# A change to a kernel

A Trainium2 kernel in Tile for eight cores. Each change is traced through the code before it is run; then its result is given, and at the end why.

## The inputs

From the reference program:

~~~python
kernel_name = 'mk_perceiver_d1_seqx_r4_47a45c'
~~~

The reference program's inputs, by name, type and shape, before any split over the cores:

~~~text
x: bfloat16 [16, 64, 256]
ctx_1024: bfloat16 [16, 256, 256]
L0_xattn_Wq: bfloat16 [256, 256]
L0_xattn_bq: bfloat16 [256]
L0_xattn_Wk: bfloat16 [256, 256]
L0_xattn_bk: bfloat16 [256]
L0_xattn_Wv: bfloat16 [256, 256]
L0_xattn_bv: bfloat16 [256]
L0_xattn_Wo: bfloat16 [256, 256]
L0_xattn_bo: bfloat16 [256]
L0_attn_W_qkv: bfloat16 [768, 256]
L0_attn_b_qkv: bfloat16 [768]
L0_attn_W_lat: bfloat16 [16, 16]
L0_attn_b_lat: bfloat16 [16]
L0_attn_W_proj: bfloat16 [256, 256]
L0_attn_b_proj: bfloat16 [256]
L0_ffn_router_w: bfloat16 [256, 8]
L0_ffn_router_b: bfloat16 [8]
L0_ffn_expert_up: bfloat16 [8, 1024, 256]
L0_ffn_expert_down: bfloat16 [8, 256, 1024]
~~~

## The kernel

This version passes the check below.

~~~python
import numpy as np
import ml_dtypes
import concourse.bass as bass
import concourse.tile as tile
from concourse import mybir
BF = mybir.dt.bfloat16
F32 = mybir.dt.float32
ACT = mybir.ActivationFunctionType
ALU = mybir.AluOpType
AX = mybir.AxisListType
NK = 256.0
EPS = 1e-5
NP = 3
MS, MA = 36.57, 0.4286
def input_shard_spec():
    ax = ("core_a", "core_b", "hbm")
    return {"x": (ax, None, None), "ctx_1024": (ax, None, None)}
def _window_counts():
    s, w = 64, 7
    half = w // 2
    cnt = np.zeros((s, s), np.float64)
    for i in range(s):
        a, b = max(0, i - half), min(s, i + half + 1)
        for k in range(a, b):
            cnt[i, k] += 1
        pad = w - (b - a)
        if pad > 0:
            cnt[i, s - 1 if a == 0 else 0] += pad
    return cnt
def _consts():
    bf = ml_dtypes.bfloat16
    p = np.arange(128)
    parts = {}
    parts["ident"] = np.eye(128)
    e = np.zeros((128, 2, 128))
    for c in range(2):
        e[p % 32 == c, c, :] = -1.0
    parts["E"] = e.reshape(128, 256)
    e3 = np.zeros((128, 8, 64))
    e3[np.arange(8), np.arange(8), :] = -1.0
    parts["E3"] = e3.reshape(128, 512)
    q = np.arange(64)
    isel = np.zeros((2, 64, 2, 64))
    isel[:, q, :, q] = 1.0
    parts["isel"] = isel.reshape(128, 128)
    cnt = _window_counts()
    lm = np.where(cnt > 0, np.log(np.maximum(cnt, 1)), -30000.0)
    hi = lm.astype(bf).astype(np.float64)
    lo = np.where(cnt > 0, lm - hi, 0.0)
    parts["lm"] = np.tile(np.concatenate([hi, lo], 0), (1, 2))
    parts["bm"] = (p[:, None] // 16 == np.arange(8)[None, :]).astype(np.float64)
    off, cols, o = {}, [], 0
    for k, v in parts.items():
        off[k] = o
        o += v.shape[1]
        cols.append(v)
    off["ident"] = 0
    cb = np.concatenate(cols, 1).astype(np.float32).astype(bf)
    cf = np.zeros((128, 4), np.float32)
    cf[:, 0] = np.where((p // 16) % 2 == 0, 0.25, 0.0)
    cf[:, 1] = np.where((p // 16) % 2 == 1, 0.25, 0.0)
    return cb, off, cf
def kernel(tc, ins, outs):
    nc = tc.nc
    v, a, pe, gp = nc.vector, nc.scalar, nc.tensor, nc.gpsimd
    out = outs[0]
    cb_np, off, cf_np = _consts()
    cb_d = nc.inline_tensor(cb_np, name="cb_const")
    cf_d = nc.inline_tensor(cf_np, name="cf_const")
    with tc.sbuf_pool(name="w", bufs=1) as wp, tc.sbuf_pool(name="t", bufs=2) as tp, \
            tc.psum_pool(name="big", bufs=5) as bigp, tc.psum_pool(name="sm", bufs=2) as smp, \
            tc.psum_pool(name="res", bufs=1) as resp:
        def big(shape, dt=F32):
            return bigp.tile(shape, dt, tag="big", name="big")
        def sm(shape, dt=F32):
            return smp.tile(shape, dt, tag="sm", name="sm")
        x_sb = wp.tile([128, 256], BF, name="x_sb")
        nc.sync.dma_start(out=x_sb[:], in_=ins["x"].rearrange("b s d -> (b s) d"))
        ctxT = wp.tile([128, 2, 512], BF, name="ctxT")
        nc.sync.dma_start_transpose(out=ctxT[:], in_=ins["ctx_1024"].rearrange("b s d -> (b s) d"))
        def loadw(name, key, eng, n=2):
            t = wp.tile([128, n, 256], BF, name=name)
            src = ins[key] if key else ins["ctx_1024"].rearrange("b s d -> (b s) d")
            eng.dma_start(out=t[:], in_=src.rearrange("(c p) d -> p c d", p=128))
            return t
        cb = wp.tile([128, cb_np.shape[1]], BF, name="cb")
        cf = wp.tile([128, 4], F32, name="cf")
        bqr = wp.tile([1, 256], BF, name="bqr")
        nc.scalar.dma_start(out=cb[:, 0:128], in_=cb_d[:, 0:128])
        wq = loadw("wq", "L0_xattn_Wq", nc.scalar)
        wk = loadw("wk", "L0_xattn_Wk", nc.scalar)
        nc.sync.dma_start(out=cf[:], in_=cf_d[:, :])
        nc.sync.dma_start(out=bqr[:], in_=ins["L0_xattn_bq"][:].unsqueeze(0))
        wv = loadw("wv", "L0_xattn_Wv", nc.sync)
        wqkv = loadw("wqkv", "L0_attn_W_qkv", nc.sync, 6)
        nc.sync.dma_start(out=cb[:, 128:], in_=cb_d[:, 128:])
        wo = wp.tile([128, 2, 256], BF, name="wo")
        for r in range(2):
            nc.sync.dma_start(out=wo[:, r, :], in_=ins["L0_xattn_Wo"].rearrange("(x r d) n -> r x d n", r=2, d=16)[r])
        ones = wp.tile([128, 256], BF, name="ones")
        v.memset(ones[:], 1.0)
        rows = wp.tile([128, 10, 256], BF, name="rows")
        v.memset(rows[:], 0.0)
        mhalf = wp.tile([128, 1], F32, name="mhalf")
        v.memset(mhalf[:], -0.5)
        ecst = wp.tile([128, 8], F32, name="ecst")
        v.memset(ecst[:], float(np.e))
        warm = wp.tile([128, 1], F32, name="warm")
        warm2 = wp.tile([128, 1], F32, name="warm2")
        gp.tensor_tensor(out=warm2[:], in0=ecst[:, 0:1], in1=mhalf[:], op=ALU.pow)
        def spin(ps, n):
            w = ps.shape[-1]
            for _ in range(n):
                pe.matmul(ps, lhsT=ones[:, 0:128], rhs=ones[:, 0:w], start=True, stop=True)
        wprojT = wp.tile([128, 2, 256], BF, name="wprojT")
        nc.sync.dma_start_transpose(out=wprojT[:], in_=ins["L0_attn_W_proj"][:, :])
        upT, dnT = [], []
        for e in range(8):
            u = wp.tile([128, 2, 1024], BF, name=f"up{e}")
            nc.sync.dma_start_transpose(out=u[:], in_=ins["L0_ffn_expert_up"][e])
            d = wp.tile([128, 8, 256], BF, name=f"dn{e}")
            nc.sync.dma_start_transpose(out=d[:], in_=ins["L0_ffn_expert_down"][e])
            upT.append(u)
            dnT.append(d)
        ident = cb[:, off["ident"]:off["ident"] + 128]
        E = cb[:, off["E"]:off["E"] + 256].rearrange("p (c k) -> p c k", c=2)
        E3 = cb[:, off["E3"]:off["E3"] + 512].rearrange("p (x k) -> p x k", x=8)
        isel = cb[:, off["isel"]:off["isel"] + 128]
        lm = cb[:, off["lm"]:off["lm"] + 128]
        bm = cb[:, off["bm"]:off["bm"] + 8]
        def layernorm(src, name):
            st = tp.tile([128, 6], F32, tag="st", name="st")
            v.bn_stats(out=st[:], in_=src)
            mv = tp.tile([128, 2], F32, tag="mv", name="mv")
            v.bn_aggr(out=mv[:], in_=st[:])
            ve = tp.tile([128, 1], F32, tag="ve", name="ve")
            v.tensor_scalar(out=ve[:], in0=mv[:, 1:2], scalar1=EPS, scalar2=None, op0=ALU.add)
            rs = tp.tile([128, 1], F32, tag="rs", name="rs")
            gp.tensor_tensor(out=rs[:], in0=ve[:], in1=mhalf[:], op=ALU.pow)
            xh = tp.tile([128, 256], BF, tag="xh", name="xh")
            v.tensor_scalar(out=xh[:], in0=src, scalar1=mv[:, 0:1], scalar2=rs[:], op0=ALU.subtract, op1=ALU.mult)
            ps = sm([128, 2, 128], BF)
            for c in range(2):
                pe.transpose(ps[:, c, :], xh[:, c * 128:(c + 1) * 128], ident)
            xT = wp.tile([128, 2, 128], BF, name=name)
            v.tensor_copy(out=xT[:], in_=ps[:])
            return xT
        order = tc.manual_schedule(engines={mybir.EngineType.PE, mybir.EngineType.Activation, mybir.EngineType.DVE, mybir.EngineType.Pool})
        order.__enter__()
        a.activation(warm[:], ones[:, 0:1], ACT.Relu)
        def wait_warm(n):
            idle = resp.tile([128, 512], F32, tag="res", name="res")
            spin(idle[:, 0:256], n)
        wait_warm(16)
        xT1 = layernorm(x_sb[:], "xT1")
        wait_warm(2)
        R = {k: i for i, k in enumerate(["bl", "bv", "bo", "aq", "ak", "av", "bp", "kl", "vl", "rb"])}
        gp.dma_start(out=rows[0:1, R["bv"], :], in_=ins["L0_xattn_bv"][:].unsqueeze(0))
        gp.dma_start(out=rows[0:1, R["aq"]:R["aq"] + 3, :], in_=ins["L0_attn_b_qkv"][:].rearrange("(a c d) -> a c d", a=1, c=3))
        gp.dma_start(out=rows[0:1, R["bl"], 0:128].rearrange("p (h d) -> p h d", d=16), in_=ins["L0_attn_b_lat"][:].unsqueeze(0).unsqueeze(0).to_broadcast([1, 8, 16]))
        wl = wp.tile([128, 16], BF, name="wl")
        gp.dma_start(out=wl[:], in_=ins["L0_attn_W_lat"][:, :].unsqueeze(0).to_broadcast([8, 16, 16]))
        for k, key in (("bo", "L0_xattn_bo"), ("bp", "L0_attn_b_proj")):
            gp.dma_start(out=rows[0:1, R[k], :], in_=ins[key][:].unsqueeze(0))
        gp.dma_start(out=rows[0:1, R["rb"], 0:8], in_=ins["L0_ffn_router_b"][:].unsqueeze(0))
        rw = wp.tile([128, 2, 8], BF, name="rw")
        gp.dma_start(out=rw[:], in_=ins["L0_ffn_router_w"].rearrange("(c p) e -> p c e", p=128))
        def row(k):
            return rows[:, R[k], :]
        def q_project(xT, wt, bias, name):
            ps = sm([128, 2, 128])
            for c in range(2):
                for kc in range(2):
                    pe.matmul(ps[:, c, :], lhsT=wt(kc, c), rhs=xT[:, kc, :], start=kc == 0, stop=False)
                pe.matmul(ps[:, c, :], lhsT=bias[:, c * 128:(c + 1) * 128], rhs=ones[0:bias.shape[0], 0:128], start=False, stop=True)
            q = wp.tile([128, 2, 2, 2, 64], BF, name=name)
            src = ps[:].rearrange("p c (b q) -> p c b q", b=2)
            v.tensor_scalar(out=q[:, :, :, 0, :], in0=src, scalar1=cf[:, 0:1], scalar2=None, op0=ALU.mult)
            a.activation(q[:, :, :, 1, :], src, ACT.Copy, scale=cf[:, 1:2])
            return q
        kps = []
        def key_scores(c):
            kps.append(big([128, 512]))
            for kc in range(2):
                pe.matmul(kps[c][:], lhsT=wk[:, kc, c * 128:(c + 1) * 128], rhs=ctxT[:, kc, :], start=kc == 0, stop=kc == 1)
        cs = tp.tile([128, 2, 2], F32, name="cs")
        junk = tp.tile([128, 256], BF, name="junk")
        for c in range(2):
            for b in range(2):
                a.activation(junk[:], ctxT[:, c, b * 256:(b + 1) * 256], ACT.Copy, scale=-1.0 / NK, accum_out=cs[:, c, b:b + 1])
        key_scores(0)
        q1 = q_project(xT1, lambda kc, c: wq[:, kc, c * 128:(c + 1) * 128], bqr[:], "q1")
        key_scores(1)
        csb = tp.tile([128, 2, 2], BF, name="csb")
        v.tensor_copy(out=csb[:], in_=cs[:])
        mk_ps = sm([128, 2, 2])
        for c in range(2):
            for kc in range(2):
                pe.matmul(mk_ps[:, c, :], lhsT=wk[:, kc, c * 128:(c + 1) * 128], rhs=csb[:, kc, :], start=kc == 0, stop=kc == 1)
        mk = tp.tile([128, 2, 2], F32, name="mk")
        v.tensor_copy(out=mk[:], in_=mk_ps[:])
        kT = wp.tile([128, 2, 512], BF, name="kT")
        a.activation(kT[:, 0, 0:256], kps[0][:, 0:256], ACT.Identity, bias=mk[:, 0, 0:1])
        v.tensor_scalar(out=kT[:, 1, 0:256], in0=kps[1][:, 0:256], scalar1=mk[:, 1, 0:1], scalar2=None, op0=ALU.add)
        a.activation(kT[:, 0, 256:512], kps[0][:, 256:512], ACT.Identity, bias=mk[:, 0, 1:2])
        a.activation(kT[:, 1, 256:512], kps[1][:, 256:512], ACT.Identity, bias=mk[:, 1, 1:2])
        thl = [wp.tile([128, 4, 32], BF, name=f"thl{b}") for b in range(2)]
        low = [wp.tile([128, 4, 2], F32, name=f"low{b}") for b in range(2)]
        for b in range(2):
            gp.memset(thl[b][:], 0.0)
        def tau(b):
            return thl[b][:, :, 0:2]
        def small(tag):
            return tp.tile([128, 4, 2], F32, tag=tag, name=tag)
        mx = [wp.tile([128, 4, 2], F32, name=f"mx{b}") for b in range(2)]
        def plain_scores(b, gs, bank=big):
            pss = [bank([128, 2, 256]) for g in gs]
            for c in range(2):
                for g, ps in zip(gs, pss):
                    sl = slice(32 * g, 32 * g + 32)
                    pe.matmul(ps[:, c, :], lhsT=q1[sl, c, b, :, :], rhs=kT[sl, c, b * 256:(b + 1) * 256], start=True, stop=True,
                              tile_position=(32 * g, 0))
            return pss
        def row_max(b, g, ps):
            v.tensor_reduce(out=mx[b][:, g, :], in_=ps[:], axis=AX.X, op=ALU.max)
        def first_tau(b):
            dn, nu = small("dn"), small("nu")
            yield v.tensor_scalar(out=dn[:], in0=mx[b][:], scalar1=MS, scalar2=4.0, op0=ALU.mult, op1=ALU.add)
            v.scalar_tensor_tensor(out=nu[:], in0=mx[b][:], scalar=1.0 / MS, in1=mx[b][:], op0=ALU.subtract, op1=ALU.mult)
            yield v.reciprocal(out=dn[:], in_=dn[:])
            v.tensor_scalar(out=low[b][:], in0=mx[b][:], scalar1=-1.0, scalar2=-1.0 / NK, op0=ALU.add, op1=ALU.max)
            yield v.scalar_tensor_tensor(out=nu[:], in0=nu[:], scalar=MA * MS, in1=dn[:], op0=ALU.mult, op1=ALU.mult)
            yield v.tensor_tensor(out=tau(b), in0=nu[:], in1=low[b][:], op=ALU.max)
        tauT = [None, None]
        def tau_rows(b):
            ps = resp.tile([128, 128], BF, tag="res", name="res")
            pe.transpose(ps[:], thl[b][:].rearrange("p g r -> p (g r)"), ident)
            return ps
        def spread_rows(b, ps):
            tauT[b] = tp.tile([128, 128], BF, tag=f"tauT{b}", name="tauT")
            v.tensor_copy(out=tauT[b][:], in_=ps[:])
        def spread_tau(b):
            spread_rows(b, tau_rows(b))
        def scores(b):
            pss = [big([128, 2, 2, 128]) for g in range(4)]
            for c in range(2):
                for kc in range(2):
                    k0 = b * 256 + kc * 128
                    for g in range(4):
                        sl = slice(32 * g, 32 * g + 32)
                        pe.matmul(pss[g][:, c, kc, :], lhsT=kT[sl, c, k0:k0 + 128], rhs=q1[sl, c, b, :, :], start=True, stop=False, tile_position=(32 * g, 0))
                    for g in range(4):
                        sl = slice(32 * g, 32 * g + 32)
                        pe.matmul(pss[g][:, c, kc, :], lhsT=E[sl, c, :], rhs=tauT[b][sl, :], start=False, stop=True, tile_position=(32 * g, 0))
            return pss
        def kept(b, g, ps, on_dve=False):
            pt = tp.tile([128, 2, 2, 128], BF, tag=f"pt{b}{g}", name="pt")
            if on_dve:
                v.tensor_scalar(out=pt[:], in0=ps[:], scalar1=0.0, scalar2=None, op0=ALU.max)
            else:
                a.activation(pt[:], ps[:], ACT.Relu)
            return pt
        def support(b, g, pt):
            ct = tp.tile([128, 2, 2, 128], BF, tag=f"ct{b}{g}", name="ct")
            v.tensor_scalar(out=ct[:], in0=pt[:], scalar1=0.0, scalar2=None, op0=ALU.is_gt)
            return ct
        def sums(g, fs, pts):
            for i in range(2):
                for c in range(2):
                    for kc in range(2):
                        pe.matmul(fs[:, i, g, c:c + 1], lhsT=pts[i][:, c, kc, :], rhs=ones[:, 0:1], start=kc == 0, stop=kc == 1)
        def newton(b, fs, p):
            cn, w_, l_, lw = small("cn"), small("w_"), small("l_"), small("lw")
            if p < NP - 2:
                v.tensor_scalar(out=l_[:], in0=tau(b), scalar1=1.0 / NK, scalar2=None, op0=ALU.add)
            yield v.reciprocal(out=cn[:], in_=fs[:, 1])
            yield v.scalar_tensor_tensor(out=w_[:], in0=fs[:, 0], scalar=1.0, in1=cn[:], op0=ALU.subtract, op1=ALU.mult)
            yield v.scalar_tensor_tensor(out=w_[:], in0=w_[:], scalar=1.4 if p == 0 else 1.0, in1=tau(b), op0=ALU.mult, op1=ALU.add)
            yield v.tensor_tensor(out=tau(b), in0=w_[:], in1=low[b][:], op=ALU.max)
            if p < NP - 2:
                v.scalar_tensor_tensor(out=lw[:], in0=fs[:, 0], scalar=1.0, in1=l_[:], op0=ALU.is_ge, op1=ALU.mult)
                yield v.scalar_tensor_tensor(out=low[b][:], in0=lw[:], scalar=-1.0 / NK, in1=low[b][:], op0=ALU.add, op1=ALU.max)
        v17 = wp.tile([128, 4, 16, 17], BF, name="v17")
        gp.memset(v17[:], 1.0)
        def values(b, ps):
            for t in range(2):
                for kc in range(2):
                    pe.matmul(ps[:, t, :], lhsT=ctxT[:, kc, (b * 2 + t) * 128:(b * 2 + t + 1) * 128], rhs=wv[:, kc, :], start=kc == 0, stop=False)
                pe.matmul(ps[:, t, :], lhsT=ones[:, 0:128], rhs=row("bv"), start=False, stop=True)
            def move():
                a.copy(out=v17[:, b * 2:b * 2 + 2, :, 0:16], in_=ps[:].rearrange("p t (h d) -> p t h d", d=16))
            return move
        wlx = tp.tile([128, 8, 16], BF, name="wlx")
        gp.tensor_tensor(out=wlx[:], in0=wl[:].unsqueeze(1).to_broadcast([128, 8, 16]), in1=bm.unsqueeze(2).to_broadcast([128, 8, 16]), op=ALU.mult)
        bd = wp.tile([128, 128], BF, name="bd")
        wT = wp.tile([128, 2, 768], BF, name="wT")
        def lat_blocks():
            bd_ps = sm([128, 128], BF)
            pe.transpose(bd_ps[:], wlx[:].rearrange("p h j -> p (h j)"), ident)
            a.copy(out=bd[:], in_=bd_ps[:])
        def fold(kcs, j0, nj, ps):
            for kc in kcs:
                for j in range(nj):
                    pe.matmul(ps[:, kc - kcs[0], j, :], lhsT=wqkv[:, j0 + j, kc * 128:(kc + 1) * 128], rhs=ident if j0 + j < 2 else bd[:], start=True, stop=True)
            def move():
                a.copy(out=wT[:, kcs[0]:kcs[-1] + 1, j0 * 128:(j0 + nj) * 128], in_=ps[:].rearrange("p k j d -> p k (j d)"))
            return move
        def fold_bias(ps):
            for i in range(4):
                src = row("ak" if i < 2 else "av")
                pe.matmul(ps[:, i:i + 1], lhsT=src[:, (i % 2) * 128:(i % 2 + 1) * 128], rhs=ones[:, 0:1], start=True, stop=True)
            col = tp.tile([128, 4], BF, name="col")
            def move():
                a.copy(out=col[:], in_=ps[:, 0:4])
            return move, col
        def fold_bias2(col, i, ps):
            for j in range(2):
                pe.matmul(ps[0:1, j, :], lhsT=col[:, 2 * i + j:2 * i + j + 1], rhs=bd[:], start=True, stop=False)
                pe.matmul(ps[0:1, j, :], lhsT=ones[:, 0:1], rhs=row("bl")[:, 0:128], start=False, stop=True)
            def move():
                a.copy(out=rows[0:1, R["kl"] + i, :], in_=ps[0:1].rearrange("p j d -> p (j d)"))
            return move
        ps0 = plain_scores(0, range(4))
        n1 = plain_scores(1, (0,))
        for g in range(4):
            row_max(0, g, ps0[g])
        values(0, sm([128, 2, 256]))()
        lat_blocks()
        fold((0,), 0, 4, sm([128, 1, 4, 128]))()
        for _ in first_tau(0):
            pass
        spread_tau(0)
        fold((1,), 0, 4, sm([128, 1, 4, 128]))()
        pss = scores(0)
        n1 += plain_scores(1, (1,), sm) + plain_scores(1, (2,), sm) + plain_scores(1, (3,))
        for g in range(4):
            row_max(1, g, n1[g])
        halves = [(p, b) for p in range(NP) for b in range(2)]
        pv = {}
        def values_of(b, g, pts):
            for i in range(2):
                for c in range(2):
                    for kc in range(2):
                        pe.matmul(pv[b][i][:, c * 4 + g, :, :], lhsT=pts[i][:, c, kc, :], rhs=v17[:, b * 2 + kc, 8 * c + 2 * g:8 * c + 2 * g + 2, :],
                                  start=kc == 0, stop=kc == 1)
        oT = [wp.tile([128, 2, 64], BF, name=f"oT{b}") for b in range(2)]
        def cross_out(b):
            cn = tp.tile([128, 8], F32, tag="ocn", name="ocn")
            d_ = tp.tile([128, 8], F32, tag="od", name="od")
            t_ = tp.tile([128, 8, 16], F32, tag="ot", name="ot")
            o1 = tp.tile([128, 8, 16], BF, tag=f"o1{b}", name="o1")
            rr = [(slice(64 * r, 64 * r + 64), [o[64 * r:64 * r + 64, :, r, :] for o in pv[b]]) for r in range(2)]
            for pr, o in rr:
                v.reciprocal(out=cn[pr], in_=o[1][:, :, 16])
            for pr, o in rr:
                v.scalar_tensor_tensor(out=d_[pr], in0=o[0][:, :, 16], scalar=1.0, in1=cn[pr], op0=ALU.subtract, op1=ALU.mult)
            yield
            for pr, o in rr:
                v.tensor_tensor(out=t_[pr], in0=o[1][:, :, 0:16], in1=d_[pr].unsqueeze(2).to_broadcast([64, 8, 16]), op=ALU.mult)
            for pr, o in rr:
                v.tensor_tensor(out=o1[pr], in0=o[0][:, :, 0:16], in1=t_[pr], op=ALU.subtract)
            yield
            ps = big([128, 128], BF) if b == 0 else sm([128, 128], BF)
            pe.transpose(ps[:], o1[:].rearrange("p x d -> p (x d)"), ident)
            v.tensor_copy(out=oT[b][:], in_=ps[:].rearrange("p (r q) -> p r q", r=2))
        bank = [None, None]
        half = [slice(0, 64), slice(64, 128)]
        mask8 = wp.tile([128, 8, 64], BF, name="mask8")
        gp.tensor_copy(out=mask8[:], in_=bm.unsqueeze(2).to_broadcast([128, 8, 64]))
        mxl = [wp.tile([128, 128], BF, name=f"mxl{b}") for b in range(2)]
        vls = [wp.tile([128, 16, 17], BF, name=f"vl{b}") for b in range(2)]
        for b in range(2):
            gp.memset(mxl[b][:], 0.0)
            gp.memset(vls[b][:], 1.0)
        obf = [wp.tile([128, 256], BF, name=f"obf{b}") for b in range(2)]
        every = [wp.tile([128, 8, 256], BF, name=f"every{b}") for b in range(2)]
        def norm(b, name, out):
            pb = half[b]
            src = bank[b][pb, 0:256]
            st = tp.tile([128, 6], F32, tag=f"st{b}", name="st")
            v.bn_stats(out=st[pb], in_=src)
            yield
            mv = tp.tile([128, 2], F32, tag=f"mv{b}", name="mv")
            v.bn_aggr(out=mv[pb], in_=st[pb])
            ve = tp.tile([128, 1], F32, tag=f"ve{b}", name="ve")
            v.tensor_scalar(out=ve[pb], in0=mv[pb, 1:2], scalar1=EPS, scalar2=None, op0=ALU.add)
            rs = tp.tile([128, 1], F32, tag=f"rs{b}", name="rs")
            gp.tensor_tensor(out=rs[pb], in0=ve[pb], in1=mhalf[pb], op=ALU.pow)
            yield
            xh = tp.tile([128, 256], BF, tag=f"xh{b}", name="xh")
            v.tensor_scalar(out=xh[pb], in0=src, scalar1=mv[pb, 0:1], scalar2=rs[pb], op0=ALU.subtract, op1=ALU.mult)
            yield
            ps = sm([128, 2, 64], BF)
            for c in range(2):
                pe.transpose(ps[:, c, :], xh[pb, c * 128:(c + 1) * 128], ident[pb, pb], tile_position=(64 * b, 0))
            xT = wp.tile([128, 2, 64], BF, name=f"{name}{b}")
            v.tensor_copy(out=xT[:], in_=ps[:])
            out.append(xT)
            yield
        def residual(b):
            bank[b] = resp.tile([128, 512], F32, tag="res", name="res") if b == 0 else big([128, 512])
            tok = (0, 64 * b)
            pe.matmul(bank[b][half[b], 0:256], lhsT=ident[:, half[b]], rhs=x_sb[:], start=True, stop=False, tile_position=tok)
            pe.matmul(bank[b][half[b], 0:256], lhsT=ones[:, 0:64], rhs=row("bo"), start=False, stop=False, tile_position=tok)
        def local(b):
            pb = half[b]
            tok = (0, 64 * b)
            res = bank[b][:, 0:256]
            vl = vls[b]
            for r in range(2):
                pe.matmul(res[pb], lhsT=oT[b][:, r, :], rhs=wo[:, r, :], start=False, stop=r == 1, tile_position=tok)
            yield
            got = []
            yield from norm(b, "xT2", got)
            xT = got[0]
            qk = sm([128, 2, 2, 64])
            for i, bias in enumerate(("aq", "kl")):
                for c in range(2):
                    o0 = i * 256 + c * 128
                    for kc in range(2):
                        pe.matmul(qk[:, i, c, :], lhsT=wT[:, kc, o0:o0 + 128], rhs=xT[:, kc, :], start=kc == 0, stop=False)
                    pe.matmul(qk[:, i, c, :], lhsT=row(bias)[:, c * 128:(c + 1) * 128], rhs=ones[:, 0:64], start=False, stop=True)
            q = tp.tile([128, 2, 64], BF, tag=f"q{b}", name="q")
            a.activation(q[:], qk[:, 0], ACT.Copy, scale=0.25)
            klT = wp.tile([128, 2, 64], BF, name=f"klT{b}")
            a.copy(out=klT[:], in_=qk[:, 1])
            qd = wp.tile([128, 2, 8, 64], BF, name=f"qd{b}")
            for c in range(2):
                v.tensor_tensor(out=qd[:, c], in0=q[:, c].unsqueeze(1).to_broadcast([128, 8, 64]), in1=mask8[:], op=ALU.mult)
            yield
            vp = sm([128, 256])
            for kc in range(2):
                pe.matmul(vp[pb], lhsT=xT[:, kc, :], rhs=wT[:, kc, 512:768], start=kc == 0, stop=False, tile_position=tok)
            pe.matmul(vp[pb], lhsT=ones[:, 0:64], rhs=row("vl"), start=False, stop=True, tile_position=tok)
            a.copy(out=vl[pb, :, 0:16], in_=vp[pb].rearrange("p (h d) -> p h d", d=16))
            nat = big([128, 8, 64])
            pe.matmul(nat[:], lhsT=isel, rhs=lm[:, 0:64].unsqueeze(1).to_broadcast([128, 8, 64]), start=True, stop=True)
            yield
            for c in range(2):
                for g in range(4):
                    pe.matmul(nat[:, c * 4 + g, :], lhsT=qd[:, c, 2 * g:2 * g + 2, :], rhs=klT[:, c, :], start=False, stop=True, skip_group_check=True)
            v.tensor_reduce(out=mxl[b][:, 0:8], in_=nat[:], axis=AX.X, op=ALU.max)
            yield
            tra = []
            for c in range(2):
                ps = big([128, 4, 128])
                pe.matmul(ps[pb], lhsT=lm[:, 0:64], rhs=isel.unsqueeze(1).to_broadcast([128, 4, 128]), start=True, stop=True, tile_position=tok)
                pe.matmul(ps[pb], lhsT=klT[:, c, :], rhs=qd[:, c].rearrange("p (g r) q -> p g (r q)", g=4), start=False, stop=True, tile_position=tok, skip_group_check=True)
                tra.append(ps)
                if c == 0:
                    mp = sm([128, 128], BF)
                    pe.transpose(mp[:], mxl[b][:], ident)
                    mT = tp.tile([128, 128], BF, tag=f"mT{b}", name="mT")
                    v.tensor_copy(out=mT[:], in_=mp[:])
            yield
            P2 = wp.tile([128, 2, 4, 128], BF, name=f"P2{b}")
            for c in range(2):
                for g in range(4):
                    pe.matmul(tra[c][pb, g, :], lhsT=E3[:, c * 4 + g, :], rhs=mT[:], start=False, stop=True, tile_position=tok, skip_group_check=True)
                a.activation(P2[pb, c], tra[c][pb], ACT.Exp)
            if b == 1:
                gl = tp.tile([128, 1], BF, name="gl")
                a.activation(gl[pb], P2[pb, 1, 3, 127:128], ACT.Gelu)
            yield
            o2p = sm([128, 16, 17])
            for h in range(16):
                c, g, r = h // 8, (h % 8) // 2, h % 2
                pe.matmul(o2p[pb, h, :], lhsT=P2[pb, c, g, r * 64:(r + 1) * 64], rhs=vl[pb, h, :], start=True, stop=True, tile_position=(64 * b, 64 * b))
            rd = tp.tile([128, 16], F32, tag=f"rd{b}", name="rd")
            v.reciprocal(out=rd[pb], in_=o2p[pb, :, 16])
            o2 = tp.tile([128, 16, 16], BF, tag=f"o2{b}", name="o2")
            v.tensor_tensor(out=o2[pb], in0=o2p[pb, :, 0:16], in1=rd[pb].unsqueeze(2).to_broadcast([64, 16, 16]), op=ALU.mult)
            pe.matmul(res[pb], lhsT=ones[:, 0:64], rhs=row("bp"), start=False, stop=False, tile_position=tok, skip_group_check=True)
            yield
            op_ = sm([128, 2, 64], BF)
            for c in range(2):
                pe.transpose(op_[:, c, :], o2[pb].rearrange("p h d -> p (h d)")[:, c * 128:(c + 1) * 128], ident[pb, pb], tile_position=(64 * b, 0))
            o2T = tp.tile([128, 2, 64], BF, tag=f"o2T{b}", name="o2T")
            v.tensor_copy(out=o2T[:], in_=op_[:])
            yield
            for c in range(2):
                pe.matmul(res[pb], lhsT=o2T[:, c, :], rhs=wprojT[:, c, :], start=False, stop=c == 1, tile_position=tok, skip_group_check=True)
        def route(b, xT, out):
            pb = half[b]
            lp = sm([128, 8])
            for c in range(2):
                pe.matmul(lp[pb], lhsT=xT[:, c, :], rhs=rw[:, c, :], start=c == 0, stop=False, tile_position=(0, 64 * b))
            pe.matmul(lp[pb], lhsT=ones[:, 0:64], rhs=row("rb")[:, 0:8], start=False, stop=True, tile_position=(0, 64 * b))
            lg = tp.tile([128, 8], F32, tag=f"lg{b}", name="lg")
            v.tensor_copy(out=lg[pb], in_=lp[pb])
            m8 = tp.tile([128, 8], F32, tag=f"m8{b}", name="m8")
            v.max(out=m8[pb], in_=lg[pb])
            df = tp.tile([128, 8], F32, tag=f"df{b}", name="df")
            v.tensor_scalar(out=df[pb], in0=lg[pb], scalar1=m8[pb, 0:1], scalar2=None, op0=ALU.subtract)
            ex = tp.tile([128, 8], F32, tag=f"ex{b}", name="ex")
            gp.tensor_tensor(out=ex[pb], in0=ecst[pb], in1=df[pb], op=ALU.pow)
            yield
            se = tp.tile([128, 1], F32, tag=f"se{b}", name="se")
            v.tensor_reduce(out=se[pb], in_=ex[pb], axis=AX.X, op=ALU.add)
            cm = tp.tile([128, 8], F32, tag=f"cm{b}", name="cm")
            v.scalar_tensor_tensor(out=cm[pb], in0=lg[pb], scalar=m8[pb, 1:2], in1=ex[pb], op0=ALU.is_ge, op1=ALU.mult)
            v.reciprocal(out=se[pb], in_=se[pb])
            dg = tp.tile([128, 8, 64], BF, tag=f"dg{b}", name="dg")
            v.scalar_tensor_tensor(out=dg[pb], in0=ident[pb, pb].unsqueeze(1).to_broadcast([64, 8, 64]), scalar=se[pb],
                                   in1=cm[pb].unsqueeze(2).to_broadcast([64, 8, 64]), op0=ALU.mult, op1=ALU.mult)
            yield
            cp = sm([128, 8, 64])
            pe.matmul(cp[:], lhsT=ones[pb, 0:128], rhs=dg[pb], start=True, stop=True, tile_position=(64 * b, 0))
            cB = wp.tile([128, 8, 64], BF, name=f"cB{b}")
            v.tensor_copy(out=cB[:], in_=cp[:])
            out.append(cB)
            yield
        def up_proj(b, xT, e):
            ps = big([128, 8, 64])
            for j in range(8):
                for c in range(2):
                    pe.matmul(ps[:, j, :], lhsT=upT[e][:, c, j * 128:(j + 1) * 128], rhs=xT[:, c, :], start=c == 0, stop=c == 1)
            h = tp.tile([128, 8, 64], BF, tag=f"h{e}", name="h")
            a.activation(h[:], ps[:], ACT.Gelu)
            return h
        def weigh(h, cB, e):
            v.tensor_tensor(out=h[:], in0=h[:], in1=cB[:, e].unsqueeze(1).to_broadcast([128, 8, 64]), op=ALU.mult)
        def down(b, h, e):
            acc = bank[b][:, 256:384].rearrange("p (c q) -> p c q", c=2)
            for c in range(2):
                for j in range(8):
                    pe.matmul(acc[:, c, :], lhsT=dnT[e][:, j, c * 128:(c + 1) * 128], rhs=h[:, j, :], start=e == 0 and c == 0 and j == 0, stop=e == 7 and j == 7, skip_group_check=True)
        def finish(b):
            pb = half[b]
            xr = tp.tile([128, 256], F32, tag=f"xr{b}", name="xr")
            a.copy(out=xr[pb], in_=bank[b][pb, 0:256])
            yield
            acc = bank[b][:, 256:384].rearrange("p (c q) -> p c q", c=2)
            yT = tp.tile([128, 2, 64], BF, tag=f"yT{b}", name="yT")
            v.tensor_copy(out=yT[:], in_=acc)
            yield
            y = sm([128, 256])
            for c in range(2):
                pe.matmul(y[pb, c * 128:(c + 1) * 128], lhsT=yT[:, c, :], rhs=ident, start=True, stop=True, tile_position=(0, 64 * b))
            v.tensor_tensor(out=obf[b][pb], in0=xr[pb], in1=y[pb], op=ALU.add)
        def steps(gen, n=1):
            for _ in range(n):
                next(gen, None)
        def pv_bank(pool):
            return pool([128, 8, 2, 17])
        if True:
            upd, col = None, None
            for i, (p, b) in enumerate(halves):
                last = p == NP - 1
                nxt = halves[i + 1][1] if i + 1 < len(halves) else None
                pt, ct = [None] * 4, [None] * 4
                move = []
                if nxt is None:
                    pv[b] = [pv_bank(big)]
                    residual(0)
                    pt[3] = kept(b, 3, pss[3], on_dve=True)
                    ct[3] = support(b, 3, pt[3])
                    pv[b].append(pv_bank(big))
                    for g in range(3):
                        pt[g] = kept(b, g, pss[g])
                    values_of(b, 3, (pt[3], ct[3]))
                    co0 = cross_out(0)
                    for g in range(2):
                        ct[g] = support(b, g, pt[g])
                        values_of(b, g, (pt[g], ct[g]))
                    steps(co0)
                    ct[2] = support(b, 2, pt[2])
                    steps(co0, 2)
                    l0 = local(0)
                    steps(l0)
                    values_of(b, 2, (pt[2], ct[2]))
                    continue
                full = sm([128, 512])
                fs = full[:, 0:16].rearrange("p (i g c) -> p i g c", i=2, g=4)
                part = full[:, 256:512].rearrange("p (j d) -> p j d", j=2)
                if i == 0:
                    t1 = first_tau(1)
                    move.append(fold((0, 1), 4, 2, resp.tile([128, 2, 2, 128], F32, tag="res", name="res")))
                    for g in range(4):
                        pt[g] = kept(b, g, pss[g])
                    move.append(values(1, sm([128, 2, 256])))
                    steps(t1, 2)
                    ct[0] = support(b, 0, pt[0])
                    steps(t1, 1)
                    ct[1] = support(b, 1, pt[1])
                    steps(t1, 9)
                    for g in range(2):
                        sums(g, fs, (pt[g], ct[g]))
                    for m in move:
                        m()
                    tauT_ps = tau_rows(nxt)
                    ct[2] = support(b, 2, pt[2])
                    spread_rows(nxt, tauT_ps)
                    pss = scores(nxt)
                    ct[3] = support(b, 3, pt[3])
                    for g in (2, 3):
                        sums(g, fs, (pt[g], ct[g]))
                    upd = newton(b, fs, p)
                    continue
                if i == 1:
                    m, col = fold_bias(part[:, 0, 0:4])
                    move.append(m)
                elif i < 4:
                    move.append(fold_bias2(col, i - 2, part))
                spin(full[:, 16:256], 4 if i < 4 else 2)
                old = pss
                for g in range(4):
                    pt[g] = kept(b, g, old[g])
                steps(upd, 4)
                if last:
                    pv[b] = [full[:, 0:272].rearrange("p (x r d) -> p x r d", x=8, r=2), pv_bank(sm)]
                tauT_ps = tau_rows(nxt)
                for g in range(2):
                    ct[g] = support(b, g, pt[g])
                    if not last:
                        sums(g, fs, (pt[g], ct[g]))
                spread_rows(nxt, tauT_ps)
                pss = scores(nxt)
                for m in move:
                    m()
                for g in (2, 3):
                    ct[g] = support(b, g, pt[g])
                    if not last:
                        sums(g, fs, (pt[g], ct[g]))
                if last:
                    for g in range(4):
                        values_of(b, g, (pt[g], ct[g]))
                steps(upd, 9)
                upd = None if last else newton(b, fs, p)
            co1 = cross_out(1)
            residual(1)
            l1 = local(1)
            idle = big([128, 256])
            x3, cb8 = [[], []], [[], []]
            def rest(b):
                yield from norm(b, "xT3", x3[b])
                yield from route(b, x3[b][0], cb8[b])
            n0, n1 = rest(0), rest(1)
            hid = [[], []]
            gens = {"0": l0, "1": l1, "o": co1, "n": n0, "m": n1, "f": finish(0), "g": finish(1)}
            def run(seq):
                for k in seq:
                    if k == ".":
                        spin(idle[:], 1)
                    elif k in "uv":
                        b = "uv".index(k)
                        hid[b].append(up_proj(b, x3[b][0], len(hid[b])))
                    elif k in "wx":
                        b = "wx".index(k)
                        weigh(hid[b][weighed[b]], cb8[b][0], weighed[b])
                        weighed[b] += 1
                    elif k in "de":
                        b = "de".index(k)
                        down(b, hid[b][added[b]], added[b])
                        added[b] += 1
                    else:
                        steps(gens[k])
            weighed, added = [0, 0], [0, 0]
            run("0o0o..o.00.111" "0.01" "01" "01." "01" "1" "01" "0.0")
            run("n1n..n.n1nf1.1" "umumuunmunumugmu")
            run("wwdwdwdwdwdwmdwdmdvfvf" "vvxevxevxevxevxexexexe" "gg")
        with tc.collective(replica_groups=[list(range(8))], shared_outs=[every[b][half[b]] for b in range(2)], sems=2) as cc:
            for b in range(2):
                cc.remote_dma_broadcast_einops(every[b][half[b]], obf[b][half[b]], remote_sem=cc.sems[b], repeat="R p f -> S p R f")
            for b in range(2):
                cc.wait_inc(cc.sems[b], 16, acquire=[every[b][half[b]]])
        order.__exit__(None, None, None)
        for b in range(2):
            nc.sync.dma_start(out=out.rearrange("(r b) s d -> b s r d", r=8)[b], in_=every[b][half[b]])
~~~

## The check

Each version is built for the chip and then run in the instruction-level simulator with its race detector on. The run must end, and the outputs must be finite and agree with the reference within bounds. A version can fail by a data race, a semaphore race, a deadlock, NaN or inf, wrong values, a read of memory that it has not written, or a refusal by the build. The simulator fills memory that was never written with NaN and refuses most reads of bytes that still belong to an earlier tile. Tile gives a tile its slot at its first write; tiles of one tag take their slots in the order in which the code first writes them, while other ready work may be reordered; a deadlock over slots is found when the kernel is built.

## Change 1, to the kernel above

~~~diff
--- before.py
+++ after.py
@@ -241,18 +241,21 @@
             v.tensor_copy(out=tauT[b][:], in_=ps[:])
         def spread_tau(b):
             spread_rows(b, tau_rows(b))
-        def scores(b):
-            pss = [big([128, 2, 2, 128]) for g in range(4)]
+        def scores(b, gs):
+            pss = [big([128, 2, 2, 128]) for g in gs]
             for c in range(2):
                 for kc in range(2):
                     k0 = b * 256 + kc * 128
+                    for g, ps in zip(gs, pss):
+                        sl = slice(32 * g, 32 * g + 32)
+                        pe.matmul(ps[:, c, kc, :], lhsT=kT[sl, c, k0:k0 + 128], rhs=q1[sl, c, b, :, :], start=True, stop=True, tile_position=(32 * g, 0))
+            return pss
+        def less_tau(b, pss):
+            for c in range(2):
+                for kc in range(2):
                     for g in range(4):
                         sl = slice(32 * g, 32 * g + 32)
-                        pe.matmul(pss[g][:, c, kc, :], lhsT=kT[sl, c, k0:k0 + 128], rhs=q1[sl, c, b, :, :], start=True, stop=False, tile_position=(32 * g, 0))
-                    for g in range(4):
-                        sl = slice(32 * g, 32 * g + 32)
-                        pe.matmul(pss[g][:, c, kc, :], lhsT=E[sl, c, :], rhs=tauT[b][sl, :], start=False, stop=True, tile_position=(32 * g, 0))
-            return pss
+                        pe.matmul(pss[g][:, c, kc, :], lhsT=E[sl, c, :], rhs=tauT[b][sl, :], start=False, stop=True, tile_position=(32 * g, 0), skip_group_check=True)
         def kept(b, g, ps, on_dve=False):
             pt = tp.tile([128, 2, 2, 128], BF, tag=f"pt{b}{g}", name="pt")
             if on_dve:
@@ -326,13 +329,16 @@
             row_max(0, g, ps0[g])
         values(0, sm([128, 2, 256]))()
         lat_blocks()
-        fold((0,), 0, 4, sm([128, 1, 4, 128]))()
+        fold((0,), 0, 4, big([128, 1, 4, 128]))()
+        n1 += plain_scores(1, (1,), sm) + plain_scores(1, (2,), sm)
+        pss = scores(0, (0, 1, 2))
         for _ in first_tau(0):
             pass
-        spread_tau(0)
-        fold((1,), 0, 4, sm([128, 1, 4, 128]))()
-        pss = scores(0)
-        n1 += plain_scores(1, (1,), sm) + plain_scores(1, (2,), sm) + plain_scores(1, (3,))
+        tauT_ps = tau_rows(0)
+        pss += scores(0, (3,))
+        spread_rows(0, tauT_ps)
+        less_tau(0, pss)
+        n1 += plain_scores(1, (3,), lambda shape: resp.tile(shape, F32, tag="res", name="res"))
         for g in range(4):
             row_max(1, g, n1[g])
         halves = [(p, b) for p in range(NP) for b in range(2)]
@@ -565,20 +571,28 @@
                         values_of(b, g, (pt[g], ct[g]))
                     steps(co0)
                     ct[2] = support(b, 2, pt[2])
-                    steps(co0, 2)
+                    values_of(b, 2, (pt[2], ct[2]))
+                    steps(co0)
+                    co1 = cross_out(1)
+                    steps(co1)
+                    steps(co0)
                     l0 = local(0)
                     steps(l0)
-                    values_of(b, 2, (pt[2], ct[2]))
+                    steps(co1)
                     continue
                 full = sm([128, 512])
                 fs = full[:, 0:16].rearrange("p (i g c) -> p i g c", i=2, g=4)
                 part = full[:, 256:512].rearrange("p (j d) -> p j d", j=2)
                 if i == 0:
                     t1 = first_tau(1)
-                    move.append(fold((0, 1), 4, 2, resp.tile([128, 2, 2, 128], F32, tag="res", name="res")))
+                    move.append(fold((1,), 0, 4, big([128, 1, 4, 128])))
                     for g in range(4):
                         pt[g] = kept(b, g, pss[g])
+                    m, col = fold_bias(part[:, 0, 0:4])
+                    move.append(m)
                     move.append(values(1, sm([128, 2, 256])))
+                    old = pss
+                    pss = scores(nxt, (0, 1, 2))
                     steps(t1, 2)
                     ct[0] = support(b, 0, pt[0])
                     steps(t1, 1)
@@ -590,32 +604,35 @@
                         m()
                     tauT_ps = tau_rows(nxt)
                     ct[2] = support(b, 2, pt[2])
+                    pss += scores(nxt, (3,))
                     spread_rows(nxt, tauT_ps)
-                    pss = scores(nxt)
+                    less_tau(nxt, pss)
                     ct[3] = support(b, 3, pt[3])
                     for g in (2, 3):
                         sums(g, fs, (pt[g], ct[g]))
                     upd = newton(b, fs, p)
                     continue
-                if i == 1:
-                    m, col = fold_bias(part[:, 0, 0:4])
-                    move.append(m)
-                elif i < 4:
-                    move.append(fold_bias2(col, i - 2, part))
-                spin(full[:, 16:256], 4 if i < 4 else 2)
-                old = pss
+                if i in (1, 2):
+                    move.append(fold((i - 1,), 4, 2, part.unsqueeze(1)))
+                elif i == 3:
+                    move.append(fold_bias2(col, 0, part))
                 for g in range(4):
-                    pt[g] = kept(b, g, old[g])
-                steps(upd, 4)
+                    pt[g] = kept(b, g, pss[g])
+                pss = scores(nxt, (0, 1, 2))
+                steps(upd, 2)
+                ct[0] = support(b, 0, pt[0])
+                if not last:
+                    sums(0, fs, (pt[0], ct[0]))
+                steps(upd, 2)
                 if last:
                     pv[b] = [full[:, 0:272].rearrange("p (x r d) -> p x r d", x=8, r=2), pv_bank(sm)]
                 tauT_ps = tau_rows(nxt)
-                for g in range(2):
-                    ct[g] = support(b, g, pt[g])
-                    if not last:
-                        sums(g, fs, (pt[g], ct[g]))
+                pss += scores(nxt, (3,))
+                ct[1] = support(b, 1, pt[1])
                 spread_rows(nxt, tauT_ps)
-                pss = scores(nxt)
+                less_tau(nxt, pss)
+                if not last:
+                    sums(1, fs, (pt[1], ct[1]))
                 for m in move:
                     m()
                 for g in (2, 3):
@@ -627,8 +644,8 @@
                         values_of(b, g, (pt[g], ct[g]))
                 steps(upd, 9)
                 upd = None if last else newton(b, fs, p)
-            co1 = cross_out(1)
             residual(1)
+            fold_bias2(col, 1, big([128, 2, 128]))()
             l1 = local(1)
             idle = big([128, 256])
             x3, cb8 = [[], []], [[], []]
@@ -656,9 +673,9 @@
                     else:
                         steps(gens[k])
             weighed, added = [0, 0], [0, 0]
-            run("0o0o..o.00.111" "0.01" "01" "01." "01" "1" "01" "0.0")
-            run("n1n..n.n1nf1.1" "umumuunmunumugmu")
-            run("wwdwdwdwdwdwmdwdmdvfvf" "vvxevxevxevxevxexexexe" "gg")
+            run("0...o.0..0.1..01.10.10" "10" "1.0" "1.0" "1.0" "1" "01" "0")
+            run("nn..n1..nnf1u1m" "muuuunmunmugmu")
+            run("wwdwdwdwdwdwdwmdmdvfvf" "vvxevxevxevxevxexexexe" "gg")
         with tc.collective(replica_groups=[list(range(8))], shared_outs=[every[b][half[b]] for b in range(2)], sems=2) as cc:
             for b in range(2):
                 cc.remote_dma_broadcast_einops(every[b][half[b]], obf[b][half[b]], remote_sem=cc.sems[b], repeat="R p f -> S p R f")
~~~

### Trace

1. The diff, hunk by hunk.
   - `scores(b, gs)` and `less_tau`: the score matmuls (`start=True, stop=True`) and the tau matmuls (`start=False`) become separate passes over `big` tiles of `[128, 2, 2, 128]` F32.
   - Prologue: `fold((0,),...)` goes to `big`; head-group scores 1 and 2 of b=1 come earlier in `sm`; `pss` is built as three tiles plus one; group 3 of b=1 goes to `res`.
   - Last half: `values_of(b, 2, ...)` comes earlier and `co1` starts there.
   - Half 0: `fold((1,),...)` in `big`, `fold_bias` in `part`, and scores of the next half before its tau.
   - Halves 1 to 4: folds into `part` for i = 1, 2, `fold_bias2` at i = 3, spins removed, scores issued ahead.
   - Tail: `fold_bias2(col, 1, big([128, 2, 128]))()`.
   - The `run` strings are reordered.

2. Slots of `big` (5), prologue. First writes are `kps[0]`, `kps[1]`, four `ps0`, `n1[0]`, the fold, then three `pss`. Call the slots 0 to 4. In rotating order, `ps0` takes 2, 3, 4, 0, `n1[0]` takes 1, the fold takes 2, and `pss[0..2]` take 3, 4, 0. Those last four wait only for `row_max(0, g, ...)`, already ahead on VectorE.
   Does the fourth tile, on slot 1, deadlock, since `row_max(1, 0, ...)` comes later in the text? `row_max(1, 0, ...)` follows `spread_rows` on VectorE, which needs only `tau_rows(0)`; TensorE issues that before `scores(0, (3,))`. The wait is satisfied. Were slot 2 taken instead, the fold's ScalarE copy frees it. No cycle.

3. Slots of `sm` and `res`, prologue. `values(0, ...)` and `lat_blocks()` have their copies issued before groups 1 and 2 take the two `sm` slots. Group 3 takes the `res` slot after `spread_rows`. In half 0, `full` and `values(1, ...)` wait for `row_max(1, 1, ...)` and `row_max(1, 2, ...)`, which depend on no later TensorE write. This closes.

4. Slots in the loop. At i = 0, four `pss` plus `fold((1,),...)` hold five `big` slots. The next three score tiles need old ones released, and the `kept` calls stand before `scores(nxt, (0, 1, 2))`. Their ScalarE reads need `less_tau`, already issued. At i = 1, the fold's move is done and the same pattern holds, with the fourth tile taken after `tau_rows(nxt)`. No cycle is found through i = 4.

5. Written bits in the new split. The tile is 2 * 2 * 128 * 4 = 2048 bytes per partition, exactly one PSUM bank. `scores` issues four matmuls into it for one g: (c, kc) = (0,0) to columns 0–127, (0,1) to 128–255, (1,0) to 256–383, (1,1) to 384–511. Each has `start=True` and 128 output partitions.
   The Trainium skill (PSUM) states that such a matmul clears the written bits of the whole 2 KiB bank in the quadrants written, not only those of its output columns, and then sets its own columns' bits.
   - After (0,0): bits set on 0–127.
   - After (0,1): bits set on 128–255 only.
   - After (1,0): bits set on 256–383 only.
   - After (1,1): bits set on 384–511 only.
   The data stays; the bits do not.

6. What does `less_tau` then do? Its matmul is `lhsT=E[sl, c, :], rhs=tauT[b][sl, :], start=False`. On (0,0), (0,1) and (1,0) the bits are clear, so the matmul overwrites: the region holds -tau and the score is lost. On (1,1) the bits are set and it adds correctly.
   In the removed body, each (c, kc) had its `E` matmul on a tile before that tile's next start, so the bits were still set. `skip_group_check=True` turns off a check; it does not alter the bits.

7. Could a start clear only its own columns? `down` in the same file argues against that: it starts only at `e == 0 and c == 0 and j == 0` (columns 256–319), and its c = 1 matmuls into 320–383 run with `start=False` on a reused bank. They need the bank-wide clear to overwrite stale data. `nat` and `tra` instead start once over all 512 columns before accumulating. The new `scores` resembles neither.

8. Consequence through half 0. `first_tau` gives tau = max((mx - 1/36.57) * mx * MA * MS / (MS * mx + 4), low), positive for any row maximum above about 0.027. The top of 256 centred scores passes that for ordinary rows.
   For c = 0 both key chunks then hold -tau < 0. `kept` gives 0 everywhere and `support` gives 0 everywhere, so `sums` writes `fs[:, 0] = 0` and `fs[:, 1] = 0` for those rows.

9. In `newton`, `v.reciprocal(out=cn[:], in_=fs[:, 1])` takes the reciprocal of zero: inf. The next line forms (0 - 1) * inf = -inf in `w_`. `tensor_tensor(... low ..., op=ALU.max)` brings tau back to `low`, so the infinity need not persist in tau, but it has appeared in `cn` and `w_`.

10. Does the output stay finite? With mx < 1, `low` = -1/256, so -tau = 1/256 and all 256 keys are kept: sum 1, count 256, a uniform average, finite but wrong. With mx > 1 + tau margins, `low` > 0, the count stays 0, and `cross_out` forms inf, then 0 * -inf = NaN in `t_`. The inputs' magnitudes are not printed, so NaN at the output is possible only; the inf of step 9 needs just one positive first tau.

11. Remaining shapes. `part.unsqueeze(1)` is `[128, 1, 2, 128]`, as `fold` indexes it with one kc and nj = 2. `fold_bias` writes `part[:, 0, 0:4]` and its copy fills `col` before i = 3 and the tail read it. `sums` starting in the same bank clears only bits; the finished fold data stays. All closes.

12. Last half and tail. `co1` reads both `pv[1]` banks after `values_of(b, 2, ...)`; its third step, the transpose, runs at the `o` of `run`, before the first `1`. `pv[0]` in `sm` is fully read by `co0`'s second step before `local(0)` takes more `sm`. `big` then holds two `pv[1]` banks, `co0`'s transpose, `residual(1)` and the bias fold: five, some already releasable. `row("vl")` is written by the tail fold before `local(1)` and the `vp` steps of `local(0)`. No fault is found here.

13. Weighing. No build-time cycle or operand refusal was found. The certain fault on every schedule is the lost written bits: three of four score regions become -tau. It is met first as a zero support count, whose reciprocal is infinite, in the first Newton step. Were intermediate infinities tolerated and all row maxima below 1, the same fault would show as wrong values instead. The forecast is a non-finite value on the way, with wrong values as the runner-up.

Verdict before the run: it produces NaN or inf (chance of passing: 5 in 100).

### Result

The version produced NaN or inf.

~~~text
concourse.bass_interp.WorkerFailure: Worker process crashed during simulation: 1 (exit code 1), 2 (exit code 1), 3 (exit code 1), 4 (exit code 1), 5 (exit code 1), 6 (exit code 1), 7 (exit code 1), 8 (exit code 1)
Worker 1 raised bass_rust.NonfiniteError: cn_530 has 512 nonfinite elements, 50%
(The other workers' errors are in this exception's `raised`, and on stderr.)
~~~

## Trying a fix

Steps 5, 6, 8 and 9 found this fault: `cn_530` is `cn` of the first `newton`, and 512 nonfinite elements, 50%, is its c = 0 half. The repair must leave all four regions' written bits set before `less_tau`, so only the bank's first score matmul may start.

~~~diff
--- before.py
+++ after.py
@@ -249,5 +249,5 @@
                     for g, ps in zip(gs, pss):
                         sl = slice(32 * g, 32 * g + 32)
-                        pe.matmul(ps[:, c, kc, :], lhsT=kT[sl, c, k0:k0 + 128], rhs=q1[sl, c, b, :, :], start=True, stop=True, tile_position=(32 * g, 0))
+                        pe.matmul(ps[:, c, kc, :], lhsT=kT[sl, c, k0:k0 + 128], rhs=q1[sl, c, b, :, :], start=c == 0 and kc == 0, stop=True, tile_position=(32 * g, 0), skip_group_check=True)
             return pss
         def less_tau(b, pss):
~~~

The (0,0) matmul clears the bank's bits; the other three find theirs clear, overwrite stale data and set them. All four `less_tau` matmuls then add. Here, with `stop=True` on each score matmul, the disjoint regions need `skip_group_check=True`, as `down` already does, and TensorE order is unchanged. No slot is added. The remaining risk is a fault in the last half, the tail fold or the reordered `run` strings that the early stop hid; their step counts come out complete. Chance of passing: 88 in 100.

The patched version passed the check.

The pass confirms that one start per bank removes the non-finite `cn`, and no hidden fault appeared; the patched version was not run on a chip. The patch cures the fault, gives up nothing of the split and adds no order. Two readings go too far. "`cn_530` is `cn` of the first `newton`" and its "c = 0 half" are likely, not printed. That the regions "need `skip_group_check=True`" was not tested apart.

## Why change 1 failed

The deciding rule is from the Trainium skill (PSUM): a starting matmul clears the written bits of the whole bank in the quadrants it writes and keeps the data. The removed body was safe because each `E` matmul came before that tile's next start. `skip_group_check=True` does not act on the bits. The rule is measured on trn2, so a chip would lose the scores too; this version was not run on one.

The trace in hindsight. The forecast was right and by the real cause. Step 5 decided it, with steps 6, 8 and 9 carrying it to the reciprocal. Step 10 has one slip: "With mx < 1, `low` = -1/256" holds only up to mx = 255/256; from there to 1, `low` is mx - 1, nearer zero. It does not touch the forecast.

Whether NaN would have reached the output stays open. The slot and bank checks of steps 2 to 4, 11 and 12 named no second fault and agree with the patched version, which leaves the lines they cover alone and passes.

To carry over. When a change moves accumulating matmuls away from their starting ones, list every `start=True` that reaches the same PSUM bank and quadrants in between: each clears the bits of all earlier regions there, so a later `start=False` overwrites instead of adding.
